# A change to a kernel

A Trainium2 kernel in Tile. Each change is traced through the code before it is run; then its result is given, and at the end why.

## The inputs

From the reference program:

~~~python
kernel_name = 'mk_sandwich_d2_jaxref_r4_eda5b8'
~~~

The reference program's inputs, by name, type and shape:

~~~text
L0_attn_x: float32 [8, 512, 256]
L0_attn_Wq: float32 [256, 1024]
L0_attn_Wk: float32 [256, 1024]
L0_attn_Wv: float32 [256, 1024]
L0_attn_Wo: float32 [1024, 256]
L0_attn_bo: float32 [256]
L0_ffn_weight: float32 [256, 256]
L0_ffn_disha: float32 [64, 256]
L1_attn_Wq: float32 [256, 256]
L1_attn_bq: float32 [256]
L1_attn_Wk: float32 [2, 256, 256]
L1_attn_bk: float32 [2, 256]
L1_attn_Wv: float32 [2, 256, 256]
L1_attn_bv: float32 [2, 256]
L1_attn_Wo: float32 [256, 256]
L1_attn_bo: float32 [256]
L1_attn_ln_g: float32 [256]
L1_attn_ln_b: float32 [256]
L1_ffn_wg: float32 [64, 256]
L1_ffn_shared_w1: float32 [1536, 256]
L1_ffn_shared_w2: float32 [256, 768]
L1_ffn_expert_w1: float32 [64, 1536, 256]
L1_ffn_expert_w2: float32 [64, 256, 768]
~~~

## The kernel

This version passes the check below.

~~~python
from contextlib import ExitStack
import concourse.bass as bass
import concourse.tile as tile
from concourse import mybir
from concourse._compat import with_exitstack
from concourse.ap import dram_disjoint_views
from concourse.masks import make_identity
F32 = mybir.dt.float32
F32R = mybir.dt.float32r
BF16 = mybir.dt.bfloat16
I32 = mybir.dt.int32
AF = mybir.ActivationFunctionType
ALU = mybir.AluOpType
AX = mybir.AxisListType
PSUM = bass.MemoryType.PSUM
DRAM = bass.MemoryType.DRAM
P = 128
B, N, C = 8, 512, 256
T = B * N
NT = N // P
KC = C // P
H, DH = 16, 64
NF = H * DH // P
HG = 8
C2 = 256
H2, DH2, K2 = 16, 16, 2
N_SCALE = 1024.0
E, TOPK, FFN, CAP = 64, 8, 768, 160
FC = FFN // P
TAIL = CAP - P
EG = P // TAIL
NG = E // EG
SLOTS = E * CAP
NJ = SLOTS // P
EPS = 1e-5
F32_EPS = 1.1920928955078125e-07
NEG_FILL = 1e30
@with_exitstack
def sandwich_kernel(ctx: ExitStack, tc: tile.TileContext, a: dict, out: bass.AP):
    nc = tc.nc
    NPR = H // 2
    GP = NPR // 2
    GW = GP * P
    WB = 1024
    dram = ctx.enter_context(tc.tile_pool(name="dram", bufs=1, space=DRAM))
    h_d = dram.tile([T + P, C], F32, name="h_d")
    y_d = dram.tile([T + P, C], F32, name="y_d")
    x_d = dram.tile([T, C], F32, name="x_d")
    hT_d = dram.tile([B, P, 2, KC, N], F32R, name="hT_d")
    tab_d = dram.tile([SLOTS, 2], F32, name="tab_d")
    wqk_d = dram.tile([NPR, P, 2, 2, KC, P], F32R, name="wqk_d")
    wb_d = dram.tile([6, P, 2, WB], F32R, name="wb_d")
    tab_views = dram_disjoint_views(tab_d, 16)
    cp = ctx.enter_context(tc.tile_pool(name="const", bufs=1))
    ps_m = ctx.enter_context(tc.tile_pool(name="ps_m", bufs=3, space=PSUM))
    ident = cp.tile([P, P], F32, name="ident")
    make_identity(nc, ident)
    nhalf = cp.tile([P, NT], F32, name="nhalf")
    nc.gpsimd.memset(nhalf, -0.5)
    zeros = cp.tile([P, C], F32, name="zeros")
    nc.vector.memset(zeros, 0.0)
    nc.sync.dma_start(h_d[T:, :], zeros)
    nc.sync.dma_start(y_d[T:, :], zeros)
    def move(dst, src):
        nc.sync.dma_start(dst.bitcast(F32), src.bitcast(F32))
    def mm_tile():
        return ps_m.tile([P, N], F32, tag="mm", name="mm")
    def ln_stats(pool, src):
        st = pool.tile([P, NT, 6], F32, tag="ln_st", name="ln_st")
        mv = pool.tile([P, NT, 2], F32, tag="ln_mv", name="ln_mv")
        for t in range(NT):
            nc.vector.bn_stats(st[:, t, :], src[:, t, :])
            nc.vector.bn_aggr(mv[:, t, :], st[:, t, :])
        ve = pool.tile([P, NT], F32, tag="ln_ve", name="ln_ve")
        nc.vector.tensor_scalar(ve, mv[:, :, 1], EPS, None, ALU.add)
        rs = pool.tile([P, NT], F32, tag="ln_rs", name="ln_rs")
        nc.gpsimd.tensor_tensor(rs, ve, nhalf, ALU.pow)
        return mv, rs
    def layernorm(pool, src, dst):
        mv, rs = ln_stats(pool, src)
        for t in range(NT):
            nc.vector.tensor_scalar(
                dst[:, t, :],
                src[:, t, :],
                mv[:, t, 0:1],
                rs[:, t : t + 1],
                ALU.subtract,
                ALU.mult,
            )
    def add_layernorm(pool, x, y):
        layernorm(pool, y, y)
        nc.vector.tensor_tensor(x, x, y, ALU.add)
    def split(hi, lo, src):
        nc.scalar.copy(hi, src)
        nc.vector.tensor_tensor(lo, src, hi.bitcast(F32), ALU.subtract)
    def product(ps, lhsT, rhs, chunks):
        todo = [(i, j, k) for k in range(chunks) for i, j in ((0, 0), (0, 1), (1, 0))]
        for m, (i, j, k) in enumerate(todo):
            nc.tensor.matmul(
                ps,
                lhsT(i, k),
                rhs(j, k),
                start=(m == 0),
                stop=(m == len(todo) - 1),
            )
    with ExitStack() as s0:
        sp = s0.enter_context(tc.tile_pool(name="stage", bufs=3, reuse_waits="tile"))
        def stage(src, prep=None):
            w = sp.tile([P, WB], F32, tag="w", name="w")
            src(w)
            if prep is not None:
                prep(w)
            hl = sp.tile([P, 2, WB], F32R, tag="hl", name="hl")
            split(hl[:, 0, :], hl[:, 1, :], w)
            return hl
        def cols_of(name, c0, width):
            def load(w):
                nc.sync.dma_start(
                    w.rearrange("p (k f) -> p k f", k=KC),
                    a[name][:, c0 : c0 + width].rearrange("(k p) f -> p k f", p=P),
                )
            return load
        for g in range(2):
            for i, name in enumerate(("L0_attn_Wq", "L0_attn_Wk")):
                def scale_heads(w):
                    v = w.rearrange("p (k h d) -> p k h d", k=KC, d=DH)
                    for h in range(HG):
                        slope = 1.0 / ((2.0**8) ** (1.0 / H)) ** (g * HG + h + 1)
                        nc.vector.tensor_scalar(
                            v[:, :, h, :], v[:, :, h, :], -(DH**-0.5) / slope, None, ALU.mult
                        )
                hl = stage(cols_of(name, g * GW, GW), scale_heads if i == 0 else None)
                hl = hl.rearrange("p s (k f) -> p s k f", k=KC)
                for pr in range(GP):
                    move(
                        wqk_d[g * GP + pr, :, i], hl[:, :, :, pr * P : (pr + 1) * P]
                    )
            hl = stage(cols_of("L0_attn_Wv", g * GW, GW))
            move(wb_d[g], hl)
        for g in range(2):
            def load_wo(w):
                nc.sync.dma_start(
                    w.rearrange("p (k f) -> p k f", k=GP),
                    a["L0_attn_Wo"][g * GW : (g + 1) * GW, :].rearrange(
                        "(k p) f -> p k f", p=P
                    ),
                )
            hl = stage(load_wo)
            move(wb_d[2 + g], hl)
        for i, name in enumerate(("L1_attn_Wk", "L1_attn_Wv")):
            def load_kv(w):
                w = w.rearrange("p (c k f) -> p c k f", c=KC, k=K2)
                for k in range(K2):
                    nc.sync.dma_start(
                        w[:, :, k, :], a[name][k].rearrange("(c p) f -> p c f", p=P)
                    )
            def add_x(w):
                w = w.rearrange("p (c k f) -> p c k f", c=KC, k=K2)
                for c in range(KC):
                    d = slice(c * P, (c + 1) * P)
                    for k in range(K2):
                        nc.vector.tensor_tensor(
                            w[:, c, k, d], w[:, c, k, d], ident, ALU.add
                        )
            hl = stage(load_kv, add_x)
            move(wb_d[4 + i], hl)
    s1 = ExitStack()
    s2 = ExitStack()
    wp = s1.enter_context(tc.tile_pool(name="w", bufs=1))
    one = s1.enter_context(tc.tile_pool(name="one", bufs=1))
    two = s1.enter_context(tc.tile_pool(name="two", bufs=2))
    three = s1.enter_context(tc.tile_pool(name="three", bufs=3))
    at1 = s2.enter_context(tc.tile_pool(name="at1", bufs=1, side="right"))
    at2 = s2.enter_context(tc.tile_pool(name="at2", bufs=2, side="right"))
    at4 = s2.enter_context(tc.tile_pool(name="at4", bufs=4, side="right"))
    ps_s = s2.enter_context(tc.tile_pool(name="ps_s", bufs=2, space=PSUM))
    ps_t = s2.enter_context(tc.tile_pool(name="ps_t", bufs=2, space=PSUM))
    ps_o = s2.enter_context(tc.tile_pool(name="ps_o", bufs=1, space=PSUM))
    def load_x(b):
        x = two.tile([P, NT, C], F32, tag="x", name="x")
        nc.sync.dma_start(x, a["L0_attn_x"][b].rearrange("(t p) c -> p t c", p=P))
        return x
    def load_w(name, src, width, prep=None):
        t = two.tile([P, KC, width], F32, tag="y", name="wst")
        nc.sync.dma_start(t, src.rearrange("(k p) f -> p k f", p=P))
        if prep is not None:
            prep(t)
        hl = wp.tile([P, 2, KC, width], F32R, name=name)
        split(hl[:, 0], hl[:, 1], t)
        return hl
    def load_row(name, src, width):
        t = wp.tile([P, width], F32, name=name)
        nc.sync.dma_start(t, src.partition_broadcast(P))
        return t
    def big(i):
        t = three.tile([P, 2, WB], F32R, tag="big", name="big")
        move(t, wb_d[i])
        return t
    x_next = load_x(0)
    dis = two.tile([P, C], F32, tag="sel", name="dis")
    for i in range(P // DH):
        nc.sync.dma_start(dis[i * DH : (i + 1) * DH, :], a["L0_ffn_disha"])
    def add_dis(t):
        for k in range(KC):
            nc.vector.tensor_tensor(t[:, k, :], t[:, k, :], dis, ALU.add)
    def add_ident(t):
        for k in range(KC):
            d = slice(k * P, (k + 1) * P)
            nc.vector.tensor_tensor(t[:, k, d], t[:, k, d], ident, ALU.add)
    wf = load_w("wf", a["wfT"], C, add_dis)
    wq2 = load_w("wq2", a["L1_attn_Wq"], C2, add_ident)
    wo2 = load_w("wo2", a["L1_attn_Wo"], C)
    wg = load_w("wg", a["wgT"], E)
    bo = load_row("bo", a["L0_attn_bo"], C)
    bo2 = load_row("bo2", a["L1_attn_bo"], C)
    bkv = wp.tile([P, 2, K2, C2], F32, name="bkv")
    for i, n in enumerate(("L1_attn_bk", "L1_attn_bv")):
        for k in range(K2):
            nc.sync.dma_start(bkv[:, i, k, :], a[n][k].partition_broadcast(P))
    cols = wp.tile([P, 3, KC], F32, name="cols")
    for i, n in enumerate(("L1_attn_bq", "L1_attn_ln_g", "L1_attn_ln_b")):
        for k in range(KC):
            nc.sync.dma_start(
                cols[:, i, k : k + 1], a[n][k * P : (k + 1) * P].unsqueeze(1)
            )
    posi = one.tile([P, N], I32, tag="full", name="posi")
    nc.gpsimd.iota(posi, [[1, N]], base=-(N - P), channel_multiplier=-1)
    pos = wp.tile([P, N], F32, name="pos")
    nc.vector.tensor_copy(pos, posi)
    nc.gpsimd.affine_select(
        out=pos,
        in_=pos,
        compare_op=ALU.is_ge,
        fill=NEG_FILL,
        base=N - P,
        pattern=[[-1, N]],
        channel_multiplier=1,
    )
    blocks = wp.tile([P, P // DH2, DH2], F32, name="blocks")
    nc.gpsimd.memset(blocks, 1.0 / (N_SCALE * N_SCALE))
    for base, cm, pat in ((0, 1, -DH2), (DH2 - 1, -1, DH2)):
        nc.gpsimd.affine_select(
            out=blocks,
            in_=blocks,
            compare_op=ALU.is_ge,
            fill=0.0,
            base=base,
            pattern=[[pat, P // DH2], [0, DH2]],
            channel_multiplier=cm,
        )
    blocks = blocks.rearrange("p h e -> p (h e)")
    tri = wp.tile([P, 2, P], F32, name="tri")
    nc.gpsimd.memset(tri, 1.0)
    nc.gpsimd.affine_select(
        out=tri[:, 1, :],
        in_=tri[:, 1, :],
        compare_op=ALU.is_gt,
        fill=0.0,
        base=0,
        pattern=[[1, P]],
        channel_multiplier=-1,
    )
    tri16 = wp.tile([P, 2, P], BF16, name="tri16")
    nc.vector.tensor_copy(tri16, tri)
    ones, before = tri16[:, 0, :], tri16[:, 1, :]
    ii = wp.tile([P, 3, E], I32, name="ii")
    nc.gpsimd.iota(ii[:, 0, :], [[P, E]], base=1, channel_multiplier=0)
    nc.gpsimd.iota(ii[:, 1, :], [[TAIL - P, E]], base=E * P - P, channel_multiplier=0)
    nc.gpsimd.iota(ii[:, 2, : T // P], [[P, T // P]], base=0, channel_multiplier=1)
    ff = wp.tile([P, 3, E], F32, name="ff")
    nc.vector.tensor_copy(ff[:, 0:2, :], ii[:, 0:2, :])
    nc.vector.tensor_copy(ff[:, 2, : T // P], ii[:, 2, : T // P])
    base1, base2, tokens = ff[:, 0, :], ff[:, 1, :], ff[:, 2, :]
    ei = two.tile([P, SLOTS // P], I32, tag="rest", name="ei")
    nc.gpsimd.iota(ei, [[1, SLOTS // P]], base=0, channel_multiplier=SLOTS // P)
    nc.vector.tensor_scalar(ei, ei, P - 1, None, ALU.bitwise_and)
    empty = two.tile([P, SLOTS // P, 2], F32, tag="sel", name="empty")
    nc.vector.memset(empty, 0.0)
    nc.vector.tensor_scalar(empty[:, :, 0], ei, float(T), None, ALU.add)
    nc.sync.dma_start(tab_d.rearrange("(p r) c -> p r c", p=P), empty)
    taken = two.tile([P, E], BF16, tag="taken", name="taken")
    nc.gpsimd.memset(taken, 0.0)
    def transposed(pool, src, tag):
        dst = pool.tile([P, 2, KC, N], F32R, tag=tag, name=tag)
        for k in range(KC):
            ps = mm_tile()
            for t in range(NT):
                nc.tensor.transpose(
                    ps[:, t * P : (t + 1) * P], src[:, t, k * P : (k + 1) * P], ident
                )
            split(dst[:, 0, k, :], dst[:, 1, k, :], ps)
        return dst
    def rows_of(hT, t):
        return lambda s, k: hT[:, s, k, t * P : (t + 1) * P]
    def softmax_attention(x):
        h = two.tile([P, NT, C], F32, tag="h", name="h", bufs=1)
        layernorm(two, x, h)
        hT = transposed(at1, h, "hTa")
        y = two.tile([P, NT, C], F32, tag="y", name="y")
        n_copies = 0
        for g in range(2):
            wv = big(g).rearrange("p s (k f) -> p s k f", k=KC)
            v = at2.tile([P, NT, GW], F32, tag="v", name="v")
            for t in range(NT):
                ps = mm_tile()
                product(ps, rows_of(hT, t), lambda s, k: wv[:, s, k, :], KC)
                nc.scalar.copy(v[:, t, :], ps)
            oT = at1.tile([P, 2, GP, N], F32R, tag="oT", name="oT")
            for pr in range(GP):
                w = at2.tile([P, 2, 2, KC, P], F32R, tag="wqk", name="wqk")
                move(w, wqk_d[g * GP + pr])
                qk = []
                for i in range(2):
                    ps = mm_tile()
                    product(
                        ps,
                        lambda s, k: w[:, i, s, k, :],
                        lambda s, k: hT[:, s, k, :],
                        KC,
                    )
                    hi = at2.tile([P, N], F32R, tag=f"hi{i}", name=f"hi{i}", bufs=2 - i)
                    lo = at2.tile([P, N], F32R, tag=f"lo{i}", name=f"lo{i}", bufs=1 + i)
                    split(hi, lo, ps)
                    qk.append((hi, lo))
                (qh, ql), (kh, kl) = qk
                qs = at2.tile([P, 2, N], F32R, tag="qs", name="qs")
                ks = at2.tile([P, 2, N], F32R, tag="ks", name="ks")
                for hh in range(2):
                    r = slice(hh * DH, (hh + 1) * DH)
                    move(qs[:DH, hh, :], qh[r, :])
                    move(qs[DH:, hh, :], ql[r, :])
                    move(ks[:DH, hh, :], kh[r, :])
                    move(ks[DH:, hh, :], kh[r, :])
                po = ps_o.tile([P, N], F32, tag="o", name="po")
                for it in range(NT):
                    n = (it + 1) * P
                    rows = slice(it * P, n)
                    nm = at4.tile([P, 2], F32, tag="nm", name="nm")
                    sums = at4.tile([P, 2], F32, tag="sums", name="sums")
                    es = []
                    for hh in range(2):
                        head = (g * GP + pr) * 2 + hh
                        slope = 1.0 / ((2.0**8) ** (1.0 / H)) ** (head + 1)
                        r = slice(hh * DH, (hh + 1) * DH)
                        s = ps_s.tile([P, N], F32, tag="s", name="s")
                        nc.tensor.matmul(
                            s[:, :n], qs[:, hh, rows], ks[:, hh, :n], start=True, stop=False
                        )
                        nc.tensor.matmul(
                            s[:, :n], qh[r, rows], kl[r, :n], start=False, stop=True
                        )
                        e = at4.tile([P, N], F32, tag="e", name="e")
                        nc.vector.tensor_tensor_reduce(
                            e[:, :n],
                            s[:, :n],
                            pos[:, N - n :],
                            slope,
                            3.0e38,
                            ALU.add,
                            ALU.min,
                            nm[:, hh : hh + 1],
                        )
                        nc.scalar.activation(
                            e[:, :n],
                            e[:, :n],
                            AF.Exp,
                            bias=nm[:, hh : hh + 1],
                            scale=-1.0,
                            accum_out=sums[:, hh : hh + 1],
                        )
                        es.append(e)
                    rsum = at4.tile([P, 2], F32, tag="rsum", name="rsum")
                    nc.vector.reciprocal(rsum, sums)
                    eTs = []
                    for hh in range(2):
                        e = es[hh]
                        nc.gpsimd.tensor_scalar(
                            e[:, :n], e[:, :n], rsum[:, hh : hh + 1], 1.0, ALU.mult, ALU.mult
                        )
                        pt = ps_t.tile([P, NT, P], F32, tag="t", name="pt")
                        for j in range(it + 1):
                            nc.tensor.transpose(
                                pt[:, j, :], e[:, j * P : (j + 1) * P], ident
                            )
                        eT = at4.tile([P, NT, P], F32, tag="eT", name="eT", bufs=3)
                        if n_copies % 4 == 3:
                            nc.vector.tensor_copy(eT[:, : it + 1, :], pt[:, : it + 1, :])
                        else:
                            nc.scalar.copy(eT[:, : it + 1, :], pt[:, : it + 1, :])
                        n_copies += 1
                        eTs.append(eT)
                    for j in range(it + 1):
                        for hh in range(2):
                            c = (pr * 2 + hh) * DH
                            nc.tensor.matmul(
                                po[hh * DH : (hh + 1) * DH, rows],
                                v[:, j, c : c + DH],
                                eTs[hh][:, j, :],
                                start=(j == 0),
                                stop=(j == it),
                            )
                split(oT[:, 0, pr, :], oT[:, 1, pr, :], po)
            wo = big(2 + g).rearrange("p s (k f) -> p s k f", k=GP)
            for t in range(NT):
                ps = mm_tile()[:, :C]
                product(ps, rows_of(oT, t), lambda s, k: wo[:, s, k, :], GP)
                nc.vector.tensor_tensor(
                    y[:, t, :], ps, bo if g == 0 else y[:, t, :], ALU.add
                )
        add_layernorm(two, x, y)
    def first_ffn(x):
        h = two.tile([P, NT, C], F32, tag="h", name="h", bufs=1)
        layernorm(two, x, h)
        hT = transposed(two, h, "hT")
        y = two.tile([P, NT, C], F32, tag="y", name="y")
        for t in range(NT):
            ps = mm_tile()[:, :C]
            product(ps, rows_of(hT, t), lambda s, k: wf[:, s, k, :], KC)
            nc.scalar.copy(y[:, t, :], ps)
        add_layernorm(two, x, y)
    def linear_attention(x):
        h = two.tile([P, NT, C], F32, tag="h", name="h", bufs=1)
        layernorm(two, x, h)
        hT = transposed(two, h, "hT")
        wkv = [big(4 + i).rearrange("p s (c f) -> p s c f", c=KC) for i in range(2)]
        qT = one.tile([P, KC, N], F32, tag="qT", name="qT2")
        for c in range(KC):
            ps = mm_tile()
            product(
                ps,
                lambda s, k: wq2[:, s, k, c * P : (c + 1) * P],
                lambda s, k: hT[:, s, k, :],
                KC,
            )
            nc.scalar.activation(
                qT[:, c, :], ps, AF.Identity, bias=cols[:, 0, c : c + 1]
            )
        pst = mm_tile().rearrange("p (k c e) -> p k c e", k=K2, c=KC)
        for t in range(NT):
            kv = two.tile([P, 2, K2, C2], F32, tag="kv", name="kv")
            for i in range(2):
                ps = mm_tile()
                product(ps, rows_of(hT, t), lambda s, k: wkv[i][:, s, k, :], KC)
                nc.vector.tensor_tensor(
                    kv[:, i], ps.rearrange("p (k c) -> p k c", k=K2), bkv[:, i], ALU.add
                )
            for k in range(K2):
                for c in range(KC):
                    d = slice(c * P, (c + 1) * P)
                    first, last = (k, c) == (0, 0), (k, c) == (K2 - 1, KC - 1)
                    nc.tensor.matmul(
                        pst[:, k, c, :],
                        kv[:, 0, k, d],
                        kv[:, 1, k, d],
                        start=(t == 0 and first),
                        stop=(t == NT - 1 and last),
                        skip_group_check=True,
                    )
        state = two.tile([P, KC, P], F32, tag="state", name="state")
        for c in range(KC):
            nc.vector.tensor_tensor(state[:, c, :], pst[:, 0, c, :], blocks, ALU.mult)
        nc.vector.tensor_tensor(state, state, pst[:, 1], ALU.mult)
        y = two.tile([P, NT, C], F32, tag="y", name="y")
        for t in range(NT):
            ps = mm_tile()[:, :C]
            for c in range(KC):
                nc.tensor.matmul(
                    ps[:, c * P : (c + 1) * P],
                    qT[:, c, t * P : (t + 1) * P],
                    state[:, c, :],
                    start=True,
                    stop=True,
                )
            nc.scalar.copy(y[:, t, :], ps)
        layernorm(two, y, y)
        yT = two.tile([P, 2, KC, N], F32R, tag="hT", name="yT")
        for c in range(KC):
            ps = mm_tile()
            for t in range(NT):
                nc.tensor.transpose(
                    ps[:, t * P : (t + 1) * P], y[:, t, c * P : (c + 1) * P], ident
                )
            full = one.tile([P, N], F32, tag="full", name="full")
            nc.vector.tensor_scalar(
                full, ps, cols[:, 1, c : c + 1], cols[:, 2, c : c + 1], ALU.mult, ALU.add
            )
            split(yT[:, 0, c, :], yT[:, 1, c, :], full)
        y = two.tile([P, NT, C], F32, tag="y", name="y")
        for t in range(NT):
            ps = mm_tile()[:, :C]
            product(ps, rows_of(yT, t), lambda s, k: wo2[:, s, k, :], KC)
            nc.vector.tensor_tensor(y[:, t, :], ps, bo2, ALU.add)
        add_layernorm(two, x, y)
    def route(b, x):
        nonlocal taken
        h = two.tile([P, NT, C], F32, tag="h", name="h", bufs=1)
        layernorm(two, x, h)
        rows = slice(b * N, (b + 1) * N)
        nc.sync.dma_start(x_d[rows, :].rearrange("(t p) c -> p t c", p=P), x)
        nc.sync.dma_start(h_d[rows, :].rearrange("(t p) c -> p t c", p=P), h)
        hT = transposed(two, h, "hT")
        move(hT_d[b], hT)
        W4 = [P, NT, E]
        W8 = [P, NT, TOPK]
        def tl(name, shape, dt=F32):
            return two.tile(shape, dt, tag=name, name=name)
        lg = mm_tile()[:, : NT * E].rearrange("p (t e) -> p t e", t=NT)
        for t in range(NT):
            product(lg[:, t, :], rows_of(hT, t), lambda s, k: wg[:, s, k, :], KC)
        m8 = tl("m8", W8)
        for t in range(NT):
            nc.vector.max(m8[:, t, :], lg[:, t, :])
        nmx = tl("nmx", [P, NT])
        nc.vector.tensor_scalar(nmx, m8[:, :, 0], -1.0, None, ALU.mult)
        gates = tl("gates", W4)
        sm = tl("sm", [P, NT])
        for t in range(NT):
            nc.scalar.activation(
                gates[:, t, :],
                lg[:, t, :],
                AF.Exp,
                bias=nmx[:, t : t + 1],
                accum_out=sm[:, t : t + 1],
            )
        rsm = tl("rsm", [P, NT])
        nc.vector.reciprocal(rsm, sm)
        nc.vector.tensor_tensor(
            gates, gates, rsm.unsqueeze(2).to_broadcast(W4), ALU.mult
        )
        top = tl("top", W8)
        rest = tl("rest", W4)
        for t in range(NT):
            nc.vector.max(top[:, t, :], gates[:, t, :])
            nc.vector.match_replace(rest[:, t, :], top[:, t, :], gates[:, t, :], -1.0)
        mask = tl("mask", W4, BF16)
        nc.vector.tensor_scalar(mask, rest, 0.0, None, ALU.is_lt)
        den = tl("den", [P, NT])
        nc.vector.tensor_reduce(den, top, AX.X, ALU.add)
        nc.vector.tensor_scalar(den, den, F32_EPS, None, ALU.max)
        rden = tl("rden", [P, NT])
        nc.vector.reciprocal(rden, den)
        rank = mm_tile()[:, : NT * E].rearrange("p (t e) -> p t e", t=NT)
        for t in range(NT):
            nc.tensor.matmul(rank[:, t, :], before, mask[:, t, :], start=True, stop=False)
            nc.tensor.matmul(rank[:, t, :], ones, taken, start=False, stop=True)
            taken_next = tl("taken", [P, E], BF16)
            nc.vector.tensor_tensor(taken_next, taken, mask[:, t, :], ALU.add)
            taken = taken_next
        slot = tl("slot", W4)
        nc.vector.scalar_tensor_tensor(
            slot, rank, float(P), base2.unsqueeze(1).to_broadcast(W4), ALU.is_ge, ALU.mult
        )
        nc.vector.tensor_tensor(slot, slot, rank, ALU.add)
        nc.vector.tensor_tensor(
            slot, slot, base1.unsqueeze(1).to_broadcast(W4), ALU.add
        )
        kept = tl("rest", W4)
        nc.vector.scalar_tensor_tensor(
            kept, rank, float(CAP), mask, ALU.is_lt, ALU.mult
        )
        nc.vector.tensor_tensor(slot, slot, kept, ALU.mult)
        s8 = tl("s8", W8)
        for t in range(NT):
            nc.vector.max(s8[:, t, :], slot[:, t, :])
        none = tl("none", W8)
        nc.vector.tensor_scalar(
            none, s8, 0.0, float(SLOTS + 1), ALU.is_equal, ALU.mult
        )
        idx = tl("idx", W8, I32)
        nc.vector.scalar_tensor_tensor(idx, s8, -1.0, none, ALU.add, ALU.add)
        w8 = tl("w8", W8)
        for t in range(NT):
            sel = two.tile([P, TOPK, E], F32, tag="sel", name="sel")
            wide = [P, TOPK, E]
            nc.vector.tensor_tensor(
                sel,
                slot[:, t, :].unsqueeze(1).to_broadcast(wide),
                s8[:, t, :].unsqueeze(2).to_broadcast(wide),
                ALU.is_equal,
            )
            nc.gpsimd.tensor_tensor(
                sel, sel, gates[:, t, :].unsqueeze(1).to_broadcast(wide), ALU.mult
            )
            nc.vector.tensor_reduce(w8[:, t, :], sel, AX.X, ALU.add)
        ent = two.tile([P, NT, TOPK, 2], F32, tag="ent", name="ent")
        nc.vector.tensor_tensor(
            ent[:, :, :, 1], w8, rden.unsqueeze(2).to_broadcast(W8), ALU.mult
        )
        nc.vector.tensor_copy(
            ent[:, :, :, 0],
            tokens[:, b * NT : (b + 1) * NT].unsqueeze(2).to_broadcast(W8),
        )
        for t in range(NT):
            for k in range(TOPK):
                nc.gpsimd.indirect_dma_start(
                    out=tab_views[(t * TOPK + k) % len(tab_views)],
                    out_offset=bass.IndirectOffsetOnAxis(ap=idx[:, t, k : k + 1], axis=0),
                    in_=ent[:, t, k, :],
                    in_offset=None,
                    bounds_check=SLOTS - 1,
                    oob_is_err=False,
                )
    for b in range(B):
        x = x_next
        if b + 1 < B:
            x_next = load_x(b + 1)
        softmax_attention(x)
        if b + 1 == B:
            s2.close()
        first_ffn(x)
        linear_attention(x)
        route(b, x)
    s3 = ExitStack()
    sw = s3.enter_context(
        tc.tile_pool(name="sw", bufs=1, side="right", reuse_waits="tile")
    )
    sh = s3.enter_context(
        tc.tile_pool(name="sh", bufs=2, side="right", reuse_waits="tile")
    )
    ps_h = ctx.enter_context(tc.tile_pool(name="ps_h", bufs=2, space=PSUM))
    ps_b = ctx.enter_context(tc.tile_pool(name="ps_b", bufs=1, space=PSUM))
    sw1 = sw.tile([P, 2, KC, 2 * FFN], F32R, name="sw1")
    sw2 = sw.tile([P, 2, FC, C], F32R, name="sw2")
    for k in range(KC):
        for i in range(2):
            f = slice(i * FFN, (i + 1) * FFN)
            st = sh.tile([P, FFN], F32, tag="st", name="st")
            nc.sync.dma_start(st, a["sw1T"][k * P : (k + 1) * P, f])
            split(sw1[:, 0, k, f], sw1[:, 1, k, f], st)
    for i in range(2):
        f = slice(i * FC // 2, (i + 1) * FC // 2)
        st = sh.tile([P, FC // 2, C], F32, tag="st", name="st")
        nc.sync.dma_start(st, a["sw2T"].rearrange("(k p) f -> p k f", p=P)[:, f, :])
        split(sw2[:, 0, f], sw2[:, 1, f], st)
    for b in range(B):
        hT = sh.tile([P, 2, KC, N], F32R, tag="hTs", name="hTs")
        move(hT, hT_d[b])
        g = sh.tile([P, 2, FC, N], F32R, tag="gs", name="gs", bufs=1)
        for f in range(FC):
            ps = {}
            for half in (1, 0):
                ps[half] = ps_h.tile([P, N], F32, tag=f"h{half}", name=f"h{half}")
                c = half * FFN + f * P
                product(
                    ps[half],
                    lambda s, k: sw1[:, s, k, c : c + P],
                    lambda s, k: hT[:, s, k, :],
                    KC,
                )
            sl = sh.tile([P, N], F32, tag="silu", name="silu")
            nc.scalar.activation(sl, ps[1], AF.Silu)
            nc.vector.tensor_tensor(sl, ps[0], sl, ALU.mult)
            split(g[:, 0, f, :], g[:, 1, f, :], sl)
        for t in range(NT):
            ps = mm_tile()[:, :C]
            product(ps, rows_of(g, t), lambda s, k: sw2[:, s, k, :], FC)
            ys = sh.tile([P, C], F32, tag="ys", name="ys", bufs=4)
            nc.scalar.copy(ys, ps)
            row = b * N + t * P
            nc.sync.dma_start(y_d[row : row + P, :], ys)
        if b == 0:
            s1.close()
    s3.close()
    ew = ctx.enter_context(tc.tile_pool(name="ew", bufs=3, reuse_waits="tile"))
    m1 = ctx.enter_context(tc.tile_pool(name="m1", bufs=1, reuse_waits="tile"))
    m2 = ctx.enter_context(tc.tile_pool(name="m2", bufs=2, reuse_waits="tile"))
    m3 = ctx.enter_context(tc.tile_pool(name="m3", bufs=3, reuse_waits="tile"))
    tab = m1.tile([P, NJ, 2], F32, name="tab")
    nc.sync.dma_start(tab, tab_d.rearrange("(j p) c -> p j c", p=P))
    tok = m1.tile([P, NJ], I32, name="tok")
    nc.vector.tensor_copy(tok, tab[:, :, 0])
    tab2 = m1.tile([TAIL, E, 2], F32, name="tab2")
    nc.sync.dma_start(
        tab2, tab_d[E * P :, :].rearrange("(e r) c -> r e c", r=TAIL)
    )
    tok2 = m1.tile([TAIL, E], I32, name="tok2")
    nc.vector.tensor_copy(tok2, tab2[:, :, 0])
    def gather_group(g):
        xg = m2.tile([P, KC, EG, CAP], F32, tag="xg", name="xg")
        for q in range(EG + 1):
            j = g * EG + q if q < EG else E + g
            rows = m3.tile([P, C], F32, tag="rows", name="rows", bufs=6)
            nc.gpsimd.indirect_dma_start(
                out=rows,
                out_offset=None,
                in_=h_d,
                in_offset=bass.IndirectOffsetOnAxis(ap=tok[:, j : j + 1], axis=0),
            )
            ps = ps_b.tile([P, KC, P], F32, tag="b", name="pst")
            for k in range(KC):
                nc.tensor.transpose(ps[:, k, :], rows[:, k * P : (k + 1) * P], ident)
            if q < EG:
                nc.vector.tensor_copy(xg[:, :, q, :P], ps)
            else:
                for k in range(KC):
                    nc.vector.tensor_copy(
                        xg[:, k, :, P:], ps[:, k, :].rearrange("p (i r) -> p i r", i=EG)
                    )
        return xg
    def hidden(dst, w1, rhs, f0, nf):
        ps = {}
        for half in (1, 0):
            ps[half] = ps_h.tile([P, N], F32, tag=f"h{half}", name=f"h{half}")
            ps[half] = ps[half][:, : nf * CAP].rearrange("p (f w) -> p f w", f=nf)
            for f in range(nf):
                c = half * FFN + (f0 + f) * P
                for k in range(KC):
                    nc.tensor.matmul(
                        ps[half][:, f, :],
                        w1[:, k, c : c + P],
                        rhs[:, k, :],
                        start=(k == 0),
                        stop=(k == KC - 1),
                    )
        sl = m2.tile([P, nf, CAP], F32, tag="silu", name="silu")
        nc.scalar.activation(sl, ps[1], AF.Silu)
        nc.vector.tensor_tensor(dst[:, f0 : f0 + nf, :], ps[0], sl, ALU.mult)
    def put(tokens, ot):
        nc.gpsimd.indirect_dma_start(
            out=y_d,
            out_offset=bass.IndirectOffsetOnAxis(ap=tokens, axis=0),
            in_=ot,
            in_offset=None,
            compute_op=ALU.add,
        )
    for g in range(NG):
        xg = gather_group(g)
        pb = mm_tile()[:, :C]
        for i in range(EG):
            e = g * EG + i
            w1 = ew.tile([P, KC, 2 * FFN], F32, tag="w1", name="w1")
            nc.sync.dma_start(w1, a["w1T"][e].rearrange("(k p) f -> p k f", p=P))
            w2 = ew.tile([P, FC, C], F32, tag="w2", name="w2")
            nc.sync.dma_start(w2, a["w2T"][e].rearrange("(k p) f -> p k f", p=P))
            ge = m2.tile([P, FC, CAP], F32, tag="ge", name="ge")
            for f0 in range(0, FC, FC // 2):
                hidden(ge, w1, xg[:, :, i, :], f0, FC // 2)
            pa = mm_tile()[:, :C]
            for f in range(FC):
                nc.tensor.matmul(
                    pa, ge[:, f, :P], w2[:, f, :], start=(f == 0), stop=(f == FC - 1)
                )
            r = slice(i * TAIL, (i + 1) * TAIL)
            for f in range(FC):
                nc.tensor.matmul(
                    pb[r, :], ge[:, f, P:], w2[:, f, :], start=(f == 0), stop=(f == FC - 1)
                )
            ot = m3.tile([P, C], F32, tag="ot", name="ot")
            nc.vector.tensor_scalar(ot, pa, tab[:, e, 1:2], None, ALU.mult)
            put(tok[:, e : e + 1], ot)
            ot = m3.tile([P, C], F32, tag="ott", name="ott")[:TAIL, :]
            nc.vector.tensor_scalar(ot, pb[r, :], tab[r, E + g, 1:2], None, ALU.mult)
            put(tok2[:, e : e + 1], ot)
    xs = []
    for b in range(B):
        x = m1.tile([P, NT, C], F32, name=f"xl{b}")
        nc.sync.dma_start(
            x, x_d[b * N : (b + 1) * N, :].rearrange("(t p) c -> p t c", p=P)
        )
        xs.append(x)
    for b in range(B):
        y = m3.tile([P, NT, C], F32, tag="yl", name="yl")
        nc.sync.dma_start(
            y, y_d[b * N : (b + 1) * N, :].rearrange("(t p) c -> p t c", p=P)
        )
        add_layernorm(m2, xs[b], y)
        nc.sync.dma_start(out[b].rearrange("(t p) c -> p t c", p=P), xs[b])
_PLAIN = [
    "L0_attn_x", "L0_attn_Wq", "L0_attn_Wk", "L0_attn_Wv", "L0_attn_Wo", "L0_attn_bo",
    "L0_ffn_disha", "L1_attn_Wq", "L1_attn_bq", "L1_attn_Wk", "L1_attn_bk", "L1_attn_Wv",
    "L1_attn_bv", "L1_attn_Wo", "L1_attn_bo", "L1_attn_ln_g", "L1_attn_ln_b",
]
_TRANSPOSED = {
    "wfT": "L0_ffn_weight",
    "wgT": "L1_ffn_wg",
    "sw1T": "L1_ffn_shared_w1",
    "sw2T": "L1_ffn_shared_w2",
    "w1T": "L1_ffn_expert_w1",
    "w2T": "L1_ffn_expert_w2",
}
def kernel(**inputs):
    import concourse.bacc as _bacc
    import numpy as _np
    from concourse.bass_utils import run_bass_kernel_spmd as _run
    laid = {n: _np.ascontiguousarray(inputs[n]) for n in _PLAIN}
    for n, src in _TRANSPOSED.items():
        laid[n] = _np.ascontiguousarray(_np.swapaxes(_np.asarray(inputs[src]), -1, -2))
    nc = _bacc.Bacc("TRN2", target_bir_lowering=False, num_devices=1)
    arrays, args = {}, {}
    for n, v in laid.items():
        arrays[f"in_{n}_dram"] = v
        args[n] = nc.dram_tensor(
            f"in_{n}_dram", v.shape, mybir.dt.from_np(v.dtype), kind="ExternalInput"
        ).ap()
    out = nc.dram_tensor("out_0_dram", (B, N, C), F32, kind="ExternalOutput").ap()
    with tile.TileContext(nc) as tc:
        sandwich_kernel(tc, args, out)
    r = _run(nc, [arrays], core_ids=[0])
    return r.results[0]["out_0_dram"]
~~~

## The check

Each version is built for the chip and then run in the instruction-level simulator with its race detector on. The run must end, and the outputs must be finite and agree with the reference within bounds. A version can fail by a data race, a semaphore race, a deadlock, NaN or inf, wrong values, a read of memory that it has not written, or a refusal by the build. The simulator fills memory that was never written with NaN and refuses most reads of bytes that still belong to an earlier tile. Tile gives a tile its slot at its first write; tiles of one tag take their slots in the order in which the code first writes them, while other ready work may be reordered; a deadlock over slots is found when the kernel is built. The race detector takes semaphore waits and drains, with what follows from them, as order. Queue order serves between TensorE's matmuls and transposes, except in the row-tile case below; on another engine it does not order a compute instruction's write after an earlier compute instruction's read, whatever the distance. It also counts as data races, when nothing orders them, two engines on one PSUM bank and 32-partition quadrant, reads included; two matmuls from different row tiles of one tiling mode into one bank and quadrant; and two Pool instructions in which different Q7 cores both read or both write the same 16 partitions, the cores being counted from each operand's start partition. A wait on an engine's compute instruction covers its earlier compute instructions. Most reads of SBUF or PSUM bytes last written under another tensor's name are refused, padding included.

## Change 1, to the kernel above

~~~diff
--- before.py
+++ after.py
@@ -181,7 +181,7 @@
         nc.sync.dma_start(x, a["L0_attn_x"][b].rearrange("(t p) c -> p t c", p=P))
         return x
     def load_w(name, src, width, prep=None):
-        t = two.tile([P, KC, width], F32, tag="y", name="wst")
+        t = two.tile([P, KC, width], F32, tag="y", name="wst", bufs=1)
         nc.sync.dma_start(t, src.rearrange("(k p) f -> p k f", p=P))
         if prep is not None:
             prep(t)
@@ -293,10 +293,10 @@
     def rows_of(hT, t):
         return lambda s, k: hT[:, s, k, t * P : (t + 1) * P]
     def softmax_attention(x):
-        h = two.tile([P, NT, C], F32, tag="h", name="h", bufs=1)
+        h = two.tile([P, NT, C], F32, tag="ha", name="ha", bufs=1)
         layernorm(two, x, h)
         hT = transposed(at1, h, "hTa")
-        y = two.tile([P, NT, C], F32, tag="y", name="y")
+        y = two.tile([P, NT, C], F32, tag="ya", name="ya", bufs=1)
         n_copies = 0
         for g in range(2):
             wv = big(g).rearrange("p s (k f) -> p s k f", k=KC)
@@ -412,7 +412,7 @@
         h = two.tile([P, NT, C], F32, tag="h", name="h", bufs=1)
         layernorm(two, x, h)
         hT = transposed(two, h, "hT")
-        y = two.tile([P, NT, C], F32, tag="y", name="y")
+        y = two.tile([P, NT, C], F32, tag="y", name="y", bufs=1)
         for t in range(NT):
             ps = mm_tile()[:, :C]
             product(ps, rows_of(hT, t), lambda s, k: wf[:, s, k, :], KC)
@@ -460,7 +460,7 @@
         for c in range(KC):
             nc.vector.tensor_tensor(state[:, c, :], pst[:, 0, c, :], blocks, ALU.mult)
         nc.vector.tensor_tensor(state, state, pst[:, 1], ALU.mult)
-        y = two.tile([P, NT, C], F32, tag="y", name="y")
+        y = two.tile([P, NT, C], F32, tag="y", name="y", bufs=1)
         for t in range(NT):
             ps = mm_tile()[:, :C]
             for c in range(KC):
@@ -485,7 +485,7 @@
                 full, ps, cols[:, 1, c : c + 1], cols[:, 2, c : c + 1], ALU.mult, ALU.add
             )
             split(yT[:, 0, c, :], yT[:, 1, c, :], full)
-        y = two.tile([P, NT, C], F32, tag="y", name="y")
+        y = two.tile([P, NT, C], F32, tag="y", name="y", bufs=1)
         for t in range(NT):
             ps = mm_tile()[:, :C]
             product(ps, rows_of(yT, t), lambda s, k: wo2[:, s, k, :], KC)
~~~

### Trace

1. Hunks in order.
 a. `load_w`: staging tile `wst`, tag "y" in pool `two`, gets `bufs=1`.
 b. `softmax_attention`: `h` moves from tag "h" to new tag "ha" (bufs=1); `y` moves from tag "y" to new tag "ya" (bufs=1).
 c. `first_ffn`: `y`, tag "y", bufs=1.
 d. `linear_attention`: first `y`, tag "y", bufs=1.
 e. `linear_attention`: second `y`, tag "y", bufs=1.
 No PSUM tile, shape, index or instruction changes.

2. Space. A `[P, NT, C]` fp32 tile is 4·256·4 = 4096 bytes per partition. Before: "h" 1 slot, "y" 2 slots, 12288 bytes. After: "h", "ha", "y", "ya" one slot each, 16384 bytes. Pool `two` grows by 4096 bytes. The SBUF page of the Trainium skill gives about 208 KiB usable per partition, so the attention phase is summed.

3. Sum in bytes, padded to 32.
 - `cp`: 512 + 32 + 1024 = 1568.
 - `wp`: wf, wq2, wo2 12288; wg 1024; bo, bo2 2048; bkv 4096; cols 32; pos 2048; blocks 512; tri 1024; tri16 512; ii, ff 1536. Total 25120.
 - `one`: full 2048, qT 4096: 6144.
 - `three`: 3·8192 = 24576.
 - `two`: x 8192; h, ha, y, ya 16384; sel 4096; rest 2048; taken 256; ln_st 192, ln_mv, ln_ve, ln_rs 192; hT 16384; kv 8192; state 2048; m8, top, s8, none, idx, w8 6·256 = 1536; nmx, sm, rsm, den, rden 320; gates 2048; mask 1024; slot 2048; ent 512. Total 65472.
 - `at1`: hTa 8192, oT 2·4·512·4 = 16384: 24576.
 - `at2`: v 16384; wqk 8192; hi0 4096, lo0 2048, hi1 2048, lo1 4096; qs 8192; ks 8192. Total 53248.
 - `at4`: e 8192; eT 6144; nm, sums, rsum 384. Total 14720.
 Sum: 1568 + 25120 + 6144 + 24576 + 65472 = 122880; plus 92544 = 215424 bytes.

4. Against 208 KiB = 212992, the new total is 2432 over; the old total, 215424 − 4096 = 211328, is 1664 under. All these pools are open together: `s2.close()` comes only after the last attention, and `s1` later. `stage` closes before them and adds nothing. Against the full 224 KiB = 229376 both versions fit, so the finding rests on the 16 KiB descriptor reserve; the kernel issues `nc.gpsimd.indirect_dma_start`, which needs those rings. The skill's figure is written as approximate, and the allocator's exact limit is not printed. The old version sitting 1664 under agrees with that figure, as do the hand-trimmed `bufs=2 - i`, `bufs=1 + i`.

5. Second phase. After `s2.close()`: 122880 + `sw` (24576 + 12288 = 36864) + `sh` (st 6144, hTs 16384, gs 24576, silu 4096, ys 4096 = 55296) = 215040. `s1.close()` runs at the end of `b == 0`, after every `sh` tag has appeared, so all coexist. This is 2048 over 212992, while the old 210944 was 2048 under. Both phases cross the same line.

6. Hunk a: can one slot deadlock? `wf`: DMA writes `t`, `add_dis` reads `dis` (tag "sel", written earlier), `split` reads `t`, release. `wq2`, `wo2`, `wg` follow in turn; no reader of a `wst` needs a later one. `empty` takes the second "sel" slot. No cycle.

7. Hunk b. `ha` is written whole by `layernorm(two, x, h)` and read only by `transposed`. `ya` is written at g = 0 for t = 0..3 as `ps + bo`, read at g = 1, then by `add_layernorm`. For b = 0, 3 and 7 the previous `ya` was released by the add into the previous `x`, which waits on nothing of the present batch. Each name is written before it is read.

8. Hunk c. `nc.scalar.copy(y[:, t, :], ps)` needs the slot of the previous "y": `wg`'s staging at b = 0, the second linear `y` of b−1 afterwards. Both have readers independent of this tile.

9. Hunks d and e. The first `y` is last read by the transposes for c = 0, 1. The second is first written by `tensor_tensor(y[:, t, :], ps, bo2, ALU.add)`, whose `ps` needs `yT`, already behind all those transposes. The "mm" tiles for the transposes are first written before the product tiles, and `pst` is released after `state`. The single slot is free in time.

10. Weighing. No slot cycle, race or unwritten read appears in steps 6 to 9. The one fault is space: 215424 and 215040 bytes against about 212992, met at build on every schedule. Should the true limit be larger, the version would pass. The forecast is a refusal for lack of SBUF.

Verdict before the run: the build refuses it (chance of passing: 22 in 100).

### Result

The version was refused by the build.

~~~text
ValueError: Not enough space for pool "at4" with 14.375 kb per partition, max_allocated=0 in MemoryType.SB. There was 11.84375 kb per partition left
  Pool allocated at kernel.py:175
  line 797, in kernel: sandwich_kernel(tc, args, out)
~~~

## Trying a fix

Steps 2 to 5 found this fault. Pool "at4" needs the 14.375 kb (14720 bytes) of step 3; 11.84375 kb (12128) remain, 2592 short. Tags "ha" and "ya" cause it. Giving `kv` one slot returns 4096 bytes to `two` in both phases and keeps the separate attention tags.

~~~diff
--- before.py
+++ after.py
@@ -438,5 +438,5 @@
         pst = mm_tile().rearrange("p (k c e) -> p k c e", k=K2, c=KC)
         for t in range(NT):
-            kv = two.tile([P, 2, K2, C2], F32, tag="kv", name="kv")
+            kv = two.tile([P, 2, K2, C2], F32, tag="kv", name="kv", bufs=1)
             for i in range(2):
                 ps = mm_tile()
~~~

Pool `two` returns to its size in the passing kernel, 61376 bytes, so "at4" fits, and so does the later `sh` pool. The new risk is a slot cycle: the add into the next `kv` waits for the four matmuls that read the previous one. These need only that `kv` and `pst`, whose "mm" slot is already held, and two "mm" slots remain for the products. No cycle appears; a fault hidden by the refusal is the remaining doubt. Chance of passing: 91 in 100.

The patched version passed the check.

The pass confirms that one `kv` slot makes the room and that neither slots nor order break with it; the patched version was not run on a chip. One detail of the try was wrong for t = 0: `pst` takes its "mm" slot at its first write, which is the first of the four matmuls at t = 0, after the products of that t, so its slot is held only from there on. The products for t = 0 have their readers in the adds into `kv`, which wait for nothing of `pst`, so there is still no cycle. It cures the fault for the check and keeps every hunk of the change, none of which was tested alone. It gives up the overlap of filling the next `kv` while the matmuls read the previous one. Tag "hT", with two slots of 8192 bytes, is another place to cut, which was not tried.

## Why change 1 failed

The rule comes from the message: a pool must fit in the SBUF that the pools open beside it leave in each partition. Before the change nothing but a small margin protected these lines. The same `at4` fitted because "h" and "y" took three slots of 4096 bytes in pool `two`, where the change makes four.

On a chip. The build refuses this version, so no program exists and nothing reaches a chip.

The trace in hindsight. Step 7 slips in naming a previous `ya` for b = 0, where no earlier `ya` exists; this does not touch the verdict. Steps 3 to 5 decided it. Step 4 rested on an approximate limit of 212992, since the allocator's figure is not printed. The open pools of step 3 without `at4` sum to 200704 bytes, which with the space left implies a limit of 212832, so the margin of the old version works out at 1504 rather than 1664. The second overflow of step 5, 215040 bytes with `sw` and `sh`, was not reached; the patched version brings it to 210944, 1888 under. Steps 6 to 9 were not run on the refused version. The patched version keeps all its hunks and passed, so their findings of no slot cycle, race or unwritten read hold there, with one `kv` slot instead of two.

To carry over. When a change adds pool tags or alters `bufs` in a kernel whose SBUF is nearly full, add up in bytes every pool that is open at the same time, phase by phase. Compare with the usable space of just under 208 KiB per partition, not with 224 KiB.
